# Start-up schedule of the W2 high/low split: staging slots, load order and reloads, and the first two batches on every engine

A Trainium2 kernel in raw Bass, reviewed for correctness before it was run.

## The reference

~~~python
import numpy as np
import jax
import jax.numpy as jnp
def _softmax(x, axis=-1):
    return jax.nn.softmax(x, axis=axis)
def _gelu(x):
    return jax.nn.gelu(x, approximate=True)
def _silu(x):
    return jax.nn.silu(x)
def _sigmoid(x):
    return jax.nn.sigmoid(x)
def _layernorm(x, axis=-1, eps=1e-05):
    m = jnp.mean(x, axis=axis, keepdims=True)
    v = jnp.var(x, axis=axis, keepdims=True)
    return (x - m) / jnp.sqrt(v + eps)
def _scatter_add(tgt, idx, src, axis=0):
    return tgt.at[idx].add(src)
def _segment_sum(src, seg, n):
    return jax.ops.segment_sum(src, seg, n)
kernel_name = 'mk_cond_resid_d4_seqx_r4_4a759b'
def setup_inputs(seed: int=0):
    np.random.seed(seed)
    _w = jnp.asarray
    def _rec_inputs():
        import jax
        import jax.numpy as jnp
        _rk = jax.random.key(seed)
        x = -7.109e-05 + 0.9999 * jax.random.normal(jax.random.fold_in(_rk, 1), (8, 256, 1024), jnp.float32)
        _lenS = 256 - jax.random.randint(jax.random.fold_in(_rk, 7), (8,), 0, max(1, 256 // 4) + 1, jnp.int32)
        _lenS2 = 256 - jax.random.randint(jax.random.fold_in(_rk, 8), (8,), 0, max(1, 256 // 4) + 1, jnp.int32)
        condB_thresholds = jax.random.uniform(jax.random.fold_in(_rk, 11), (8,), jnp.float32, 0.0, 1.82799)
        condB_deltas = jax.random.uniform(jax.random.fold_in(_rk, 12), (8,), jnp.float32, 0.0, 0.0232459)
        condB_zeropoints = jax.random.uniform(jax.random.fold_in(_rk, 13), (8,), jnp.float32, 0.0, 243)
        itok_B_3_7 = jax.random.randint(jax.random.fold_in(_rk, 14), (8,), 3, 8, jnp.int32)
        itok_B_0_2 = jax.random.randint(jax.random.fold_in(_rk, 15), (8,), 0, 3, jnp.int32)
        return (x, condB_thresholds, condB_deltas, condB_zeropoints, itok_B_3_7, itok_B_0_2)
    x, condB_thresholds, condB_deltas, condB_zeropoints, itok_B_3_7, itok_B_0_2 = _rec_inputs()
    def _L0_cond_setup():
        import jax, jax.numpy as jnp
        import numpy as np
        N_LEVELS = 64
        key = jax.random.key(seed)
        k1, k2, k3, k4 = jax.random.split(key, 4)
        x = jax.random.normal(k1, (4, 1024, 1024), dtype=jnp.float32)
        G = 4
        thresholds = jnp.sort(jax.random.uniform(k2, (G,), minval=0.2, maxval=3.0))[::-1].astype(jnp.float32)
        deltas = (jax.random.uniform(k3, (G,)) * 0.02 + 0.005).astype(jnp.float32)
        zero_points = jnp.round(jax.random.uniform(k4, (G,)) * (N_LEVELS - 1)).astype(jnp.float32)
        return {'x': x, 'thresholds': thresholds, 'deltas': deltas, 'zero_points': zero_points}
    _L0_cond_all = _L0_cond_setup()
    _L0_cond_in = {k: v for k, v in _L0_cond_all.items() if k in ()}
    del _L0_cond_all
    def _L1_cond_setup():
        import jax, jax.numpy as jnp
        import numpy as np
        MAX_LORAS, OUT, IN = (8, 1024, 1024)
        B, S = (4, 512)
        key = jax.random.key(seed)
        k1, k2, k3 = jax.random.split(key, 3)
        x = jax.random.normal(k1, (B, S, IN), dtype=jnp.float32)
        weight = jax.random.normal(k2, (MAX_LORAS, OUT, IN), dtype=jnp.float32) * 0.02
        adapter_ids = jax.random.randint(k3, (B,), 0, MAX_LORAS, dtype=jnp.int32)
        return {'x': x, 'weight': weight, 'adapter_ids': adapter_ids}
    _L1_cond_all = _L1_cond_setup()
    _L1_cond_in = {k: v for k, v in _L1_cond_all.items() if k in ('weight',)}
    del _L1_cond_all
    def _L2_cond_setup():
        import jax, jax.numpy as jnp
        import numpy as np
        B, S, D_IN, D_OUT = (4, 512, 1024, 1024)
        R, NUM_LABELERS = (32, 5)
        LORA_SCALING = 16 / 32
        key = jax.random.key(seed)
        k1, k2, k3, k4, k5 = jax.random.split(key, 5)
        x = jax.random.normal(k1, (B, S, D_IN), dtype=jnp.float32)
        labeler_index = jax.random.randint(k2, (B,), 0, NUM_LABELERS, dtype=jnp.int64)
        W = jax.random.normal(k3, (D_OUT, D_IN), dtype=jnp.float32) * 0.02
        lora_A = jax.random.normal(k4, (NUM_LABELERS, D_IN, R), dtype=jnp.float32) * 0.02
        lora_B_w = jax.random.normal(k5, (D_OUT, R), dtype=jnp.float32) * 0.02
        return {'x': x, 'labeler_index': labeler_index, 'W': W, 'lora_A': lora_A, 'lora_B_w': lora_B_w}
    _L2_cond_all = _L2_cond_setup()
    _L2_cond_in = {k: v for k, v in _L2_cond_all.items() if k in ('W', 'lora_A', 'lora_B_w')}
    del _L2_cond_all
    def _L3_cond_setup():
        import jax, jax.numpy as jnp
        import numpy as np
        RANK = 16
        ALPHA = 16.0
        SCALING = ALPHA / RANK
        N_ADAPTERS = 8
        IN_F = 1024
        OUT_F = 1024
        BATCH = 4
        SEQ = 512
        key = jax.random.key(seed)
        kx, ka, kb, ki = jax.random.split(key, 4)
        x = jax.random.normal(kx, (BATCH, SEQ, IN_F), dtype=jnp.float32)
        A = jax.random.normal(ka, (N_ADAPTERS, OUT_F, RANK), dtype=jnp.float32) * 0.02
        B = jax.random.normal(kb, (N_ADAPTERS, RANK, IN_F), dtype=jnp.float32) * 0.02
        adapter_ids = jax.random.randint(ki, (BATCH,), 0, N_ADAPTERS, dtype=jnp.int32)
        return {'x': x, 'A': A, 'B': B, 'adapter_ids': adapter_ids}
    _L3_cond_all = _L3_cond_setup()
    _L3_cond_in = {k: v for k, v in _L3_cond_all.items() if k in ('A', 'B')}
    del _L3_cond_all
    return {'x': x, 'condB_thresholds': condB_thresholds, 'condB_deltas': condB_deltas, 'condB_zeropoints': condB_zeropoints, 'itok_B_3_7': itok_B_3_7, 'itok_B_0_2': itok_B_0_2, 'L1_cond_weight': _L1_cond_in['weight'], 'L2_cond_W': _L2_cond_in['W'], 'L2_cond_lora_A': _L2_cond_in['lora_A'], 'L2_cond_lora_B_w': _L2_cond_in['lora_B_w'], 'L3_cond_A': _L3_cond_in['A'], 'L3_cond_B': _L3_cond_in['B']}
def reference(x, condB_thresholds, condB_deltas, condB_zeropoints, itok_B_3_7, itok_B_0_2, L1_cond_weight, L2_cond_W, L2_cond_lora_A, L2_cond_lora_B_w, L3_cond_A, L3_cond_B):
    import jax
    import jax.numpy as jnp
    def _L0_cond_ref(x, thresholds, deltas, zero_points):
        import jax, jax.numpy as jnp
        import numpy as np
        N_LEVELS = 64
        G = thresholds.shape[0]
        gi = jnp.sum(jnp.abs(x)[..., None] <= thresholds, axis=-1)
        idx = jnp.minimum(gi, G - 1)
        d = deltas[idx]
        zp = zero_points[idx]
        x_quant = jnp.clip(jnp.round(x / d) + zp, 0, N_LEVELS - 1)
        x_dequant = (x_quant - zp) * d
        return jnp.where(gi == G, jnp.float32(0), x_dequant)
    def _L1_cond_ref(x, weight, adapter_ids):
        import jax, jax.numpy as jnp
        import numpy as np
        MAX_LORAS, OUT, IN = (8, 1024, 1024)
        B, S = (4, 512)
        w = weight[adapter_ids]
        return jnp.einsum('bsi,boi->bso', x, w)
    def _L2_cond_ref(x, labeler_index, W, lora_A, lora_B_w):
        import jax, jax.numpy as jnp
        import numpy as np
        B, S, D_IN, D_OUT = (4, 512, 1024, 1024)
        R, NUM_LABELERS = (32, 5)
        LORA_SCALING = 16 / 32
        base = jnp.einsum('bsi,oi->bso', x, W)
        labelers_A = lora_A[labeler_index]
        low = jnp.einsum('bsi,bir->bsr', x, labelers_A)
        delta = jnp.einsum('bsr,or->bso', low, lora_B_w) * LORA_SCALING
        return base + delta
    def _L3_cond_ref(x, A, B, adapter_ids):
        import jax, jax.numpy as jnp
        import numpy as np
        RANK = 16
        ALPHA = 16.0
        SCALING = ALPHA / RANK
        N_ADAPTERS = 8
        IN_F = 1024
        OUT_F = 1024
        BATCH = 4
        SEQ = 512
        B_sel = B[adapter_ids]
        A_sel = A[adapter_ids]
        Bx = jnp.einsum('bni,bri->bnr', x, B_sel)
        out = jnp.einsum('bnr,bor->bno', Bx, A_sel)
        return out * SCALING
    x = x + _L0_cond_ref(x, condB_thresholds, condB_deltas, condB_zeropoints)
    x = x + _L1_cond_ref(x, L1_cond_weight, itok_B_3_7)
    x = x + _L2_cond_ref(x, itok_B_0_2, L2_cond_W, L2_cond_lora_A, L2_cond_lora_B_w)
    x = x + _L3_cond_ref(x, L3_cond_A, L3_cond_B, itok_B_3_7)
    return x
_drawn_inputs = setup_inputs
def setup_inputs(seed=0):
    import zlib
    import numpy as np
    out = dict(_drawn_inputs(seed))
    spreads = {}
    factors = {}
    for name, (base, spread) in spreads.items():
        noise = np.random.default_rng([zlib.crc32(name.encode()), seed]).standard_normal(out[name].shape)
        drawn = base * np.exp(spread * noise) if base else spread * noise
        out[name] = jnp.asarray(drawn.astype(out[name].dtype))
    for name, factor in factors.items():
        out[name] = (out[name] * factor).astype(out[name].dtype)
    return out
~~~

## The kernel before

This version passed the check below.

~~~python
import concourse.bass as bass
from concourse import mybir
from contextlib import ExitStack
def quantised_residual_adapter_stack(nc, x, params, w1, w2t, w2n, b3t, b2n, b2r, a3, la, ids_b, ids_a,
                                     own_rows, low_scale, ident, out, e_dram, g_dram):
    f32, f32r, bf16, i16 = mybir.dt.float32, mybir.dt.float32r, mybir.dt.bfloat16, mybir.dt.int16
    ALU = mybir.AluOpType
    ACT = mybir.ActivationFunctionType
    P = 128
    B, _, UN, KT, _ = x.shape
    T = UN * P
    OT = KT
    G = params.shape[2]
    NA = w1.shape[0]
    NL = la.shape[0]
    R2 = b2n.shape[2]
    R3 = a3.shape[0] // NA
    R = R2 + R3
    D = KT * P
    HALF = KT // 2
    CH = KT * P
    TOP_LEVEL = 63.0
    MAGIC = 1.5 * 2.0 ** 23
    PAIRS = OT // 2
    DH = D // 2
    ACCS = 2 * UN
    BANKS = 2 * UN
    PER = UN * G
    STEPS = B * PER
    DUP = 64
    EH = NA * R2 // P
    LAST = B - 1
    TQ, MK, ST = 4, 2, 4
    ctx = ExitStack()
    with ctx:
        def sb(name, shape, dt=f32):
            return ctx.enter_context(nc.sbuf_tensor(name, shape, dt))
        def pb(name):
            return ctx.enter_context(nc.psum_tensor(name, [P, 512], f32))
        def sem(name):
            return ctx.enter_context(nc.semaphore(name))
        def flat(t, c):
            return t[:, c, :, :].rearrange("p k t -> p (k t)")
        xin = sb("xin", [P, UN, KT, P])
        x1 = sb("x1", [P, UN, KT, P])
        x2h = sb("x2h", [P, UN, KT, P], f32r)
        x2l = sb("x2l", [P, UN, KT, P], f32r)
        outb = sb("outb", [P, UN, D])
        w1b = sb("w1b", [P, OT, D])
        w2h = sb("w2h", [P, KT, D], f32r)
        w2l = sb("w2l", [P, KT, D], f32r)
        ring = sb("ring", [P, ST - 1, D])
        absx = sb("absx", [P, CH])
        tq = sb("tq", [P, TQ, CH])
        uq = sb("uq", [P, 2, CH])
        mask = sb("mask", [P, MK, CH], bf16)
        y = sb("y", [P, CH])
        par = sb("par", [P, 3, G])
        top = sb("top", [P, 8])
        negtop = sb("negtop", [P, 8])
        rdelta = sb("rdelta", [P, G])
        ylow = sb("ylow", [P, G])
        yhigh = sb("yhigh", [P, G])
        magic = sb("magic", [P, 1])
        lscale = sb("lscale", [P, 1])
        ua = sb("ua", [P, D])
        u_hh = sb("u_hh", [P, D], f32r)
        u_hl = sb("u_hl", [P, D], f32r)
        va = sb("va", [P, KT, R2])
        vg = sb("vg", [P, KT, R3])
        v_hl = sb("v_hl", [P, KT, P], f32r)
        low_hc = sb("low_hc", [P, T], f32r)
        low_lh = sb("low_lh", [P, T], f32r)
        eye = sb("eye", [P, P])
        rows = sb("rows", [P, NA])
        b2s = sb("b2s", [P, KT, R2])
        dmask = sb("dmask", [P, NA, R2])
        ycut = uq[:, 1, :]
        stage = [ua[:, :]] + [ring[:, i, :] for i in range(ST - 1)]
        a3s = outb[:, 0, :]
        b2rep = outb[:, 1, :]
        b3s = flat(x1, 1).rearrange("p (k r) -> p k r", k=KT)
        gsb = flat(x1, 1).rearrange("p (a k r) -> p a k r", a=NA, k=KT)
        w2g = w1b
        x2_bank = [pb(f"x2_bank{i}") for i in range(BANKS)]
        acc = [pb(f"acc{i}") for i in range(ACCS)]
        low_bank = x2_bank[2]
        de_bank = acc[2]
        g_bank = acc[0:2]
        e_bank = [acc[2], acc[3], x2_bank[2], x2_bank[3]]
        par_in = sem("par_in")
        x_in = [sem(f"x_in{c}") for c in range(UN)]
        w1_in = [sem(f"w1_in{j}") for j in range(PAIRS)]
        b_in = sem("b_in")
        small_in = sem("small_in")
        w2g_in = [sem(f"w2g_in{j}") for j in range(KT // 2)]
        stage_in = [sem(f"stage_in{c}") for c in range(ST)]
        u_in = sem("u_in")
        v_in = sem("v_in")
        g_out = sem("g_out")
        e_out = sem("e_out")
        store_done = [sem(f"store_done{c}") for c in range(UN)]
        pads = sem("pads")
        par_step = sem("par_step")
        negtop_ready = sem("negtop_ready")
        abs_ready = sem("abs_ready")
        t_ready = sem("t_ready")
        mask_ready = sem("mask_ready")
        u_ready = sem("u_ready")
        clamped = sem("clamped")
        y_ready = sem("y_ready")
        y_cut = sem("y_cut")
        x1_ready = sem("x1_ready")
        w1_ready = sem("w1_ready")
        w1_used = sem("w1_used")
        bank0_done = sem("bank0_done")
        acc_done = sem("acc_done")
        out_ready = sem("out_ready")
        w2_diag = sem("w2_diag")
        x2h_ready = sem("x2h_ready")
        x2l_ready = sem("x2l_ready")
        vh_ready = sem("vh_ready")
        vl_ready = sem("vl_ready")
        uh_ready = sem("uh_ready")
        ul_ready = sem("ul_ready")
        low_done = sem("low_done")
        lowh_ready = sem("lowh_ready")
        lowl_ready = sem("lowl_ready")
        d_done = sem("d_done")
        dmask_ready = sem("dmask_ready")
        g_tiles = sem("g_tiles")
        g_ready = sem("g_ready")
        e_done = sem("e_done")
        e_ready = sem("e_ready")
        w2h_ready = sem("w2h_ready")
        w2l_ready = sem("w2l_ready")
        block = ctx.enter_context(nc.Block())
        def group_of(n):
            return G - 1 - n % G
        def selections(n):
            return n - n // G
        def e_place(e):
            h, half = divmod(e, 2)
            return outb[:, h, half * DH:(half + 1) * DH]
        @block.sync
        def _(sp):
            def load_x(b, c):
                sp.dma_start(xin[:, c, :, :], x[bass.ds(b, 1), :, c, :, :].rearrange("b p k t -> (b p) k t")) \
                    .then_inc(x_in[c], 16)
            def load_w1(a, j):
                sp.dma_start(w1b[:, 2 * j:2 * j + 2, :],
                             w1[bass.ds(a, 1), :, 2 * j:2 * j + 2, :].rearrange("a p j n -> (a p) j n")) \
                    .then_inc(w1_in[j], 16)
            def load_u(a):
                for r in (0, DUP):
                    sp.dma_start(ua[r:r + R2, :], e_dram[bass.ds(a, 1)].rearrange("a r n -> (a r) n")) \
                        .then_inc(u_in, 16)
                    sp.dma_start(ua[r + R2:r + R, :], a3[bass.ds(a * R3, R3), :]).then_inc(u_in, 16)
            def load_v(a, lab):
                sp.dma_start(va[:, :, :], la[bass.ds(lab, 1)].rearrange("a p k r -> (a p) k r")) \
                    .then_inc(v_in, 16)
                sp.dma_start(vg[:, :, :], g_dram[bass.ds(a, 1)].rearrange("a p k r -> (a p) k r")) \
                    .then_inc(v_in, 16)
            def ids_of(b):
                a = sp.value_load(ids_a[0:1, bass.ds(b, 1)], min_val=0, max_val=NA - 1)
                lab = sp.value_load(ids_b[0:1, bass.ds(b, 1)], min_val=0, max_val=NL - 1)
                return a, lab
            def store(b, t):
                sp.wait_ge(out_ready, ACCS * b + 2 * t + 2)
                sp.dma_start(out[bass.ds(b, 1), t].rearrange("b p n -> (b p) n"), outb[:, t, :]) \
                    .then_inc(store_done[t], 16)
            def load_w2g(i):
                sp.dma_start(w2g[:, i:i + 2, :], w2n[i:i + 2].rearrange("i p n -> p i n")).then_inc(w2g_in[i // 2], 16)
            def load_w2(k):
                if k >= ST:
                    sp.wait_ge(w2l_ready, k - ST + 1)
                sp.dma_start(stage[k % ST], w2t[k, :, :]).then_inc(stage_in[k % ST], 16)
            sp.dma_start(par[:, :, :], params[:, :, :]).then_inc(par_in, 16)
            load_x(0, 0)
            for dst, src in ((b3s, b3t), (b2s[:, :, :], b2n), (eye[:, :], ident), (rows[:, :], own_rows)):
                sp.dma_start(dst, src).then_inc(b_in, 16)
            load_w2g(0)
            load_w2g(2)
            for dst, src in ((lscale[:, :], low_scale), (a3s, a3), (b2rep, b2r)):
                sp.dma_start(dst, src).then_inc(small_in, 16)
            load_w2g(4)
            load_x(0, 1)
            load_w2g(6)
            a0, lab0 = ids_of(0)
            for j in range(PAIRS):
                sp.wait_ge(g_tiles, 2 * (j + 1))
                load_w1(a0, j)
                load_w2(j)
            sp.wait_ge(g_ready, 2)
            sp.dma_start(g_dram.rearrange("a p k r -> p a k r"), gsb).then_inc(g_out, 16)
            sp.wait_ge(x1_ready, 1)
            load_x(1, 0)
            load_w2(4)
            load_w2(5)
            sp.wait_ge(g_out, 16)
            load_v(a0, lab0)
            load_w2(6)
            load_w2(7)
            for h in range(EH):
                sp.wait_ge(e_ready, 2 * EH)
                sp.dma_start(e_dram.rearrange("(h a) r n -> h (a r) n", h=EH)[h], outb[:, h, :]).then_inc(e_out, 16)
            sp.wait_ge(e_out, 16 * EH)
            sp.wait_ge(w2l_ready, ST + 1)
            load_u(a0)
            def during(b, first, second):
                a, lab = ids_of(b + 1)
                if not first:
                    store(b - 1, 0)
                    store(b - 1, 1)
                sp.wait_ge(vl_ready, 2 * (b + 1))
                load_v(a, lab)
                sp.wait_ge(x1_ready, UN * b + 2)
                load_x(b + 1, 1)
                for j in range(PAIRS):
                    sp.wait_ge(w1_used, PAIRS * b + j + 1)
                    load_w1(a, j)
                    if j == 0:
                        sp.wait_ge(ul_ready, b + 1)
                        load_u(a)
                if second:
                    sp.wait_ge(x1_ready, UN * (b + 1) + 1)
                    load_x(b + 2, 0)
            during(0, True, True)
            with sp.Fori(1, LAST - 1) as b:
                during(b, False, True)
            during(LAST - 1, False, False)
            store(LAST - 1, 0)
            store(LAST - 1, 1)
            for q in range(ACCS):
                t, h = divmod(q, 2)
                sp.wait_ge(out_ready, ACCS * LAST + q + 1)
                sp.dma_start(out[LAST, t, :, h * DH:(h + 1) * DH], outb[:, t, h * DH:(h + 1) * DH]) \
                    .then_inc(store_done[t], 16)
            for t in range(UN):
                sp.wait_ge(store_done[t], 16 * (B + 1))
        @block.gpsimd
        def _(pool):
            nc.gpsimd.memset(v_hl[:, :, :].bitcast(f32), 0.0).then_inc(pads, 1)
            nc.gpsimd.memset(u_hl[:, :].bitcast(f32), 0.0).then_inc(pads, 1)
            pool.wait_ge(b_in, 64)
            def w2_diagonal(k):
                pool.wait_ge(stage_in[k % ST], 16 * (k // ST + 1))
                diag = stage[k % ST][:, k * P:(k + 1) * P]
                nc.gpsimd.tensor_tensor(diag, diag, eye[:, :], ALU.add).then_inc(w2_diag, 1)
            def w1_diagonal(b, j):
                pool.wait_ge(w1_in[j], 16 * (b + 1))
                diag = w1b[:, 2 * j:2 * j + 2, 0:P]
                nc.gpsimd.tensor_tensor(diag, diag, eye[:, :].unsqueeze(1).to_broadcast([P, 2, P]), ALU.add) \
                    .then_inc(w1_ready, 1)
            for j in range(PAIRS):
                w1_diagonal(0, j)
                w2_diagonal(j)
            for k in range(PAIRS, KT):
                w2_diagonal(k)
            with pool.Fori(1, B) as b:
                for j in range(PAIRS):
                    w1_diagonal(b, j)
        DVE_D, ACT_G = 5, 10
        ACT_E = (12, 13, 13, 14)
        ACT_W2, DVE_W2 = (9, 10, 11, 12, 13, 14, 15, 16), (10, 11, 12, 13, 18, 19, 20, 21)
        ACT_X2, DVE_X2 = (14, 16), (13, 15)
        ACT_V, DVE_V = 14, 15
        ACT_U, DVE_U = 21, 23
        ACT_LOW, DVE_LOW = 26, 27
        ACT_OUT = (30, 30, 31, 32)
        END = STEPS + PER + 1
        @block.scalar
        def _(act):
            def multiple(n):
                c, g = n // G, group_of(n)
                if n % G == 0:
                    act.wait_ge(x_in[c % UN], 16 * (c // UN + 1))
                if n >= TQ:
                    act.wait_ge(clamped, n - TQ + 1)
                nc.scalar.activation(tq[:, n % TQ, :], flat(xin, c % UN), ACT.Identity, bias=magic[:, 0:1],
                                     scale=rdelta[:, g:g + 1]).then_inc(t_ready, 1)
            def exceeds(n):
                c, g = n // G, group_of(n)
                if n % G == 1:
                    if c:
                        act.wait_ge(y_cut, c)
                    nc.scalar.activation(absx[:, :], flat(xin, c % UN), ACT.Abs).then_inc(abs_ready, 1)
                    act.wait_ge(abs_ready, c + 1)
                if n % G:
                    if n == 1:
                        act.wait_ge(negtop_ready, 1)
                    if n > MK:
                        act.wait_ge(y_ready, selections(n - MK))
                    nc.scalar.activation(mask[:, n % MK, :], absx[:, :], ACT.Relu,
                                         bias=negtop[:, g:g + 1], scale=1.0).then_inc(mask_ready, 1)
            def round_x2(c, i):
                b, t = divmod(c, UN)
                if t == 0:
                    act.wait_ge(bank0_done, 2 * b + i + 1)
                else:
                    act.wait_ge(w1_used, PAIRS * b + 2 * i + 2)
                nc.scalar.activation(x2h[:, t, i * HALF:(i + 1) * HALF, :].rearrange("p k t -> p (k t)"),
                                     x2_bank[2 * t + i][:, :], ACT.Copy).then_inc(x2h_ready, 1)
            def round_v(b):
                act.wait_ge(v_in, 32 * (b + 1))
                if b:
                    act.wait_ge(low_done, b)
                else:
                    act.wait_ge(pads, 3)
                nc.scalar.activation(v_hl[:, :, 0:R2], va[:, :, :], ACT.Copy).then_inc(vh_ready, 1)
                nc.scalar.activation(v_hl[:, :, R2:R], vg[:, :, :], ACT.Copy).then_inc(vh_ready, 1)
            def round_u(b, part):
                act.wait_ge(u_in, 64 * (b + 1))
                if b:
                    act.wait_ge(acc_done, ACCS * b)
                if part == 0:
                    nc.scalar.activation(u_hh[:, :], ua[:, :], ACT.Copy).then_inc(uh_ready, 1)
                else:
                    nc.scalar.activation(u_hl[0:DUP, :], ua[0:DUP, :], ACT.Copy).then_inc(uh_ready, 1)
            def round_low(b):
                act.wait_ge(low_done, b + 1)
                if b:
                    act.wait_ge(acc_done, ACCS * b)
                nc.scalar.activation(low_hc[:, :], low_bank[:, 0:T], ACT.Copy, scale=lscale[:, 0:1]) \
                    .then_inc(lowh_ready, 1)
                nc.scalar.activation(low_lh[DUP:P, :], low_bank[0:DUP, 0:T], ACT.Copy,
                                     scale=lscale[0:DUP, 0:1]).then_inc(lowh_ready, 1)
            def finish_out(b, q):
                t, h = divmod(q, 2)
                if h == 0:
                    act.wait_ge(store_done[t], 16 * b)
                act.wait_ge(acc_done, ACCS * b + q + 1)
                nc.scalar.activation(outb[:, t, h * DH:(h + 1) * DH], acc[q][:, :], ACT.Copy).then_inc(out_ready, 1)
            def tables(n):
                if n == ACT_G:
                    act.wait_ge(g_tiles, KT)
                    for i in range(2):
                        nc.scalar.activation(gsb[:, :, i * HALF:(i + 1) * HALF, :],
                                             g_bank[i][:, :].rearrange("p (i a r) -> p a i r", i=HALF, a=NA),
                                             ACT.Copy).then_inc(g_ready, 1)
                if n in ACT_W2:
                    k = ACT_W2.index(n)
                    act.wait_ge(w2_diag, k + 1)
                    nc.scalar.activation(w2h[:, k, :], stage[k % ST], ACT.Copy).then_inc(w2h_ready, 1)
                for e in range(2 * EH):
                    if n == ACT_E[e]:
                        act.wait_ge(e_done, 2 * EH)
                        nc.scalar.activation(e_place(e), e_bank[e][:, :], ACT.Copy).then_inc(e_ready, 1)
            act.wait_ge(par_step, 1)
            nc.scalar.activation(negtop[:, :], top[:, :], ACT.Copy, scale=-1.0).then_inc(negtop_ready, 1)
            act.wait_ge(par_step, 6)
            for n in range(END):
                if n < STEPS:
                    multiple(n)
                if 2 <= n < STEPS + 2:
                    exceeds(n - 2)
                for i in range(2):
                    c, off = divmod(n - ACT_X2[i], G)
                    if off == 0 and 0 <= c < UN * B:
                        round_x2(c, i)
                for b in range(B):
                    s = n - PER * b
                    if s == ACT_V:
                        round_v(b)
                    if s in (ACT_U, ACT_U + 1):
                        round_u(b, s - ACT_U)
                    if s == ACT_LOW:
                        round_low(b)
                    for q in range(ACCS):
                        if s == ACT_OUT[q] and b < LAST:
                            finish_out(b, q)
                tables(n)
            for q in range(ACCS):
                finish_out(LAST, q)
        @block.vector
        def _(dve):
            def value(n):
                g = group_of(n)
                dve.wait_ge(t_ready, n + 1)
                nc.vector.tensor_scalar(tq[:, n % TQ, :], tq[:, n % TQ, :], -MAGIC, par[:, 1, g:g + 1],
                                        ALU.add, ALU.mult).then_inc(u_ready, 1)
            def clamp(n):
                g = group_of(n)
                dve.wait_ge(u_ready, n + 1)
                if n % G == 1 and n >= G:
                    dve.wait_ge(x1_ready, n // G)
                clamped_y = uq[:, n % 2, :] if n % G else y[:, :]
                nc.vector.tensor_scalar(clamped_y, tq[:, n % TQ, :], ylow[:, g:g + 1], yhigh[:, g:g + 1],
                                        ALU.max, ALU.min).then_inc(clamped, 1)
            def await_selection(n):
                if n % G:
                    dve.wait_ge(clamped, n + 1)
                    dve.wait_ge(mask_ready, selections(n))
                    if n > 1:
                        dve.wait_ge(y_ready, selections(n - 1))
            def select(n):
                if n % G:
                    nc.vector.copy_predicated(y[:, :], mask[:, n % MK, :].bitcast(i16), uq[:, n % 2, :]) \
                        .then_inc(y_ready, 1)
            def close_unit(c):
                dve.wait_ge(y_ready, selections(G * c + G - 1))
                nc.vector.scalar_tensor_tensor(ycut, absx[:, :], top[:, G - 1:G], y[:, :],
                                               ALU.is_gt, ALU.mult).then_inc(y_cut, 1)
                dve.wait_ge(y_cut, c + 1)
                if G * (c + 1) < STEPS:
                    clamp(G * (c + 1))
                if c == 1:
                    dve.wait_ge(g_out, 16)
                nc.vector.tensor_tensor(flat(x1, c % UN), flat(xin, c % UN), ycut, ALU.add).then_inc(x1_ready, 1)
            def split_x2(c, i):
                t = c % UN
                dve.wait_ge(x2h_ready, 2 * c + i + 1)
                tiles = slice(i * HALF, (i + 1) * HALF)
                nc.vector.tensor_tensor(x2l[:, t, tiles, :].rearrange("p k t -> p (k t)"), x2_bank[2 * t + i][:, :],
                                        x2h[:, t, tiles, :].rearrange("p k t -> p (k t)").bitcast(f32),
                                        ALU.subtract).then_inc(x2l_ready, 1)
            def split_v(b):
                dve.wait_ge(vh_ready, 2 * (b + 1))
                for src, lo, hi in ((va, 0, R2), (vg, R2, R)):
                    nc.vector.tensor_tensor(v_hl[:, :, DUP + lo:DUP + hi], src[:, :, :],
                                            v_hl[:, :, lo:hi].bitcast(f32), ALU.subtract).then_inc(vl_ready, 1)
            def split_u(b):
                dve.wait_ge(uh_ready, 2 * (b + 1))
                nc.vector.tensor_tensor(u_hl[DUP:P, :], ua[DUP:P, :], u_hh[DUP:P, :].bitcast(f32),
                                        ALU.subtract).then_inc(ul_ready, 1)
            def split_low(b):
                dve.wait_ge(lowh_ready, 2 * (b + 1))
                nc.vector.scalar_tensor_tensor(low_lh[0:DUP, :], low_bank[0:DUP, 0:T], lscale[0:DUP, 0:1],
                                               low_hc[0:DUP, :].bitcast(f32), ALU.mult, ALU.subtract) \
                    .then_inc(lowl_ready, 1)
            def tables(n):
                if n == DVE_D:
                    dve.wait_ge(b_in, 64)
                    dve.wait_ge(d_done, 1)
                    nc.vector.tensor_tensor(dmask[:, :, :],
                                            de_bank[:, 0:R2].unsqueeze(1).to_broadcast([P, NA, R2]),
                                            rows[:, :].unsqueeze(2).to_broadcast([P, NA, R2]), ALU.mult) \
                        .then_inc(dmask_ready, 1)
                if n in DVE_W2:
                    k = DVE_W2.index(n)
                    dve.wait_ge(w2h_ready, k + 1)
                    nc.vector.tensor_tensor(w2l[:, k, :], stage[k % ST], w2h[:, k, :].bitcast(f32),
                                            ALU.subtract).then_inc(w2l_ready, 1)
            nc.vector.memset(magic[:, :], MAGIC).then_inc(pads, 1)
            dve.wait_ge(par_in, 16)
            nc.vector.max(top[:, :], par[:, 0, :]).then_inc(par_step, 1)
            nc.vector.reciprocal(rdelta[:, :], par[:, 1, :]).then_inc(par_step, 1)
            nc.vector.tensor_scalar(ylow[:, :], par[:, 2, :], -1.0, None, ALU.mult).then_inc(par_step, 1)
            nc.vector.tensor_scalar(yhigh[:, :], par[:, 2, :], -1.0, TOP_LEVEL, ALU.mult, ALU.add) \
                .then_inc(par_step, 1)
            dve.wait_ge(par_step, 4)
            nc.vector.tensor_tensor(ylow[:, :], ylow[:, :], par[:, 1, :], ALU.mult).then_inc(par_step, 1)
            nc.vector.tensor_tensor(yhigh[:, :], yhigh[:, :], par[:, 1, :], ALU.mult).then_inc(par_step, 1)
            dve.wait_ge(par_step, 6)
            for n in range(END):
                tables(n)
                for b in range(B):
                    s = n - PER * b
                    if s == DVE_V:
                        split_v(b)
                    if s == DVE_U:
                        split_u(b)
                    if s == DVE_LOW:
                        split_low(b)
                ends_unit = n % G == 1 and G < n < STEPS + G
                if ends_unit:
                    await_selection(n - 2)
                if n < STEPS:
                    value(n)
                if not ends_unit and 2 <= n < STEPS + 2:
                    await_selection(n - 2)
                if not ends_unit and 1 <= n < STEPS + 1:
                    clamp(n - 1)
                for i in range(2):
                    c, off = divmod(n - DVE_X2[i], G)
                    if off == 0 and 0 <= c < UN * B:
                        split_x2(c, i)
                if 2 <= n < STEPS + 2:
                    select(n - 2)
                if ends_unit:
                    close_unit(n // G - 1)
        @block.tensor
        def _(pe):
            def bilinear():
                pe.wait_ge(b_in, 64)
                for k in range(KT):
                    last = nc.tensor.matmul(de_bank[:, 0:R2], b3s[:, k, :], b2s[:, k, :],
                                            start=(k == 0), stop=(k == KT - 1))
                last.then_inc(d_done, 1)
            def adapters_g():
                for i in range(KT):
                    if i % 2 == 0:
                        pe.wait_ge(w2g_in[i // 2], 16)
                    into = g_bank[i // HALF][:, (i % HALF) * P:(i % HALF + 1) * P]
                    nc.tensor.matmul(into, eye[:, :], b3s[:, i, :], start=True, stop=False)
                    for o in range(OT):
                        last = nc.tensor.matmul(into, w2g[:, i, o * P:(o + 1) * P], b3s[:, o, :],
                                                start=False, stop=(o == OT - 1))
                    last.then_inc(g_tiles, 1)
            def adapters_e():
                per = P // R2
                pe.wait_ge(small_in, 48)
                pe.wait_ge(dmask_ready, 1)
                for e in range(2 * EH):
                    h, half = divmod(e, 2)
                    cols = slice(half * DH, (half + 1) * DH)
                    nc.tensor.matmul(e_bank[e][:, :], eye[:, :], b2rep[:, cols], start=True, stop=False)
                    nc.tensor.matmul(e_bank[e][:, :], dmask[:, h * per:(h + 1) * per, :].rearrange("p a r -> p (a r)"),
                                     a3s[:, cols], start=False, stop=True).then_inc(e_done, 1)
            def w1_x1(b, t, tiles):
                for o in tiles:
                    if t == 0 and o % 2 == 0:
                        pe.wait_ge(w1_ready, PAIRS * b + o // 2 + 1)
                    i = o // HALF
                    for k in range(KT):
                        at = (k - o) % KT * P
                        last = nc.tensor.matmul(x2_bank[2 * t + i][:, o % HALF * P:(o % HALF + 1) * P],
                                                w1b[:, o, at:at + P], x1[:, t, k, :],
                                                start=(o % HALF == 0 and k == 0), stop=(k == KT - 1),
                                                skip_group_check=True)
                    if t == 0 and o % HALF == HALF - 1:
                        last.then_inc(bank0_done, 1)
                    if t == 1 and o % 2 == 1:
                        last.then_inc(w1_used, 1)
            def v_x2(tiles):
                for k in tiles:
                    for xs in (x2h, x2l):
                        last = nc.tensor.matmul(low_bank[:, 0:T], v_hl[:, k, :], xs[:, :, k, :],
                                                start=(k == 0 and xs is x2h), stop=(k == KT - 1 and xs is x2l),
                                                skip_group_check=True)
                if tiles[-1] == KT - 1:
                    last.then_inc(low_done, 1)
            HIGH, LOW = ((x2h, w2h), (x2l, w2h)), ((x2h, w2l),)
            ALL = (HIGH[0], LOW[0], HIGH[1])
            def product(t, k, parts=ALL, halves=(0, 1)):
                for xs, w in parts:
                    for h in halves:
                        nc.tensor.matmul(acc[2 * t + h][:, :], xs[:, t, k, :], w[:, k, h * DH:(h + 1) * DH],
                                         start=(k == 0 and xs is x2h and w is w2h), stop=False, skip_group_check=True)
            def u_low(b, q):
                t, h = divmod(q, 2)
                cols = slice(h * DH, (h + 1) * DH)
                cut = slice(t * P, (t + 1) * P)
                if q == 0:
                    pe.wait_ge(ul_ready, b + 1)
                    pe.wait_ge(lowl_ready, b + 1)
                nc.tensor.matmul(acc[q][:, :], low_hc[:, cut], u_hh[:, cols], start=False, stop=False,
                                 skip_group_check=True)
                nc.tensor.matmul(acc[q][:, :], low_lh[:, cut], u_hl[:, cols], start=False, stop=True,
                                 skip_group_check=True).then_inc(acc_done, 1)
            U_AT = 3
            def batch(b, first=False, last=False):
                pe.wait_ge(x1_ready, UN * b + 1)
                if first:
                    w1_x1(b, 0, range(OT))
                else:
                    w1_x1(b, 0, range(U_AT))
                    for q in range(ACCS):
                        u_low(b - 1, q)
                    w1_x1(b, 0, range(U_AT, OT))
                for k in range(KT):
                    if k % HALF == 0:
                        pe.wait_ge(x2l_ready, BANKS * b + k // HALF + 1)
                    if first:
                        if k == 0:
                            pe.wait_ge(g_ready, 2)
                        pe.wait_ge(w2h_ready, k + 1)
                    elif k == 0:
                        pe.wait_ge(out_ready, ACCS * (b - 1) + 2)
                    product(0, k, HIGH if first else ALL)
                if first:
                    for k in range(HALF):
                        pe.wait_ge(w2l_ready, k + 1)
                        product(0, k, LOW)
                    pe.wait_ge(e_ready, 2 * EH)
                pe.wait_ge(x1_ready, UN * b + 2)
                w1_x1(b, 1, range(OT))
                if first:
                    for k in range(HALF, KT):
                        pe.wait_ge(w2l_ready, k + 1)
                        product(0, k, LOW)
                pe.wait_ge(vl_ready, 2 * (b + 1))
                pe.wait_ge(x2l_ready, BANKS * b + 3)
                v_x2(range(HALF))
                if not first:
                    pe.wait_ge(out_ready, ACCS * b)
                early = HALF // 2 if last else HALF
                for k in range(early):
                    product(1, k)
                pe.wait_ge(x2l_ready, BANKS * b + 4)
                v_x2(range(HALF, KT))
                if last:
                    for h in range(2):
                        for k in range(early, KT):
                            product(1, k, ALL, (h,))
                        if h == 0:
                            u_low(b, 0)
                            u_low(b, 1)
                        u_low(b, 2 + h)
                else:
                    for k in range(early, KT):
                        product(1, k)
            bilinear()
            adapters_g()
            adapters_e()
            batch(0, first=True)
            with pe.Fori(1, LAST) as b:
                batch(b)
            batch(LAST, last=True)
def kernel(**inputs):
    import numpy as np
    import concourse.bacc as bacc
    from concourse.bass_utils import run_bass_kernel_spmd
    P = 128
    x = np.asarray(inputs["x"])
    B, T, D = x.shape
    KT = D // P
    w1 = np.asarray(inputs["L1_cond_weight"])
    w2 = np.asarray(inputs["L2_cond_W"])
    la = np.asarray(inputs["L2_cond_lora_A"])
    b2 = np.asarray(inputs["L2_cond_lora_B_w"])
    a3 = np.asarray(inputs["L3_cond_A"])
    b3 = np.asarray(inputs["L3_cond_B"])
    NA, NL, R2, R3 = w1.shape[0], la.shape[0], la.shape[2], a3.shape[2]
    params = np.stack([np.asarray(inputs[n]) for n in
                       ("condB_thresholds", "condB_deltas", "condB_zeropoints")])
    row = np.arange(P)
    arrays = {
        "x": x.reshape(B, T // P, P, KT, P).transpose(0, 4, 1, 3, 2),
        "params": np.broadcast_to(params, (P,) + params.shape),
        "w1": np.stack([np.roll(blocks, -o, axis=3) for o, blocks in enumerate(
            np.split(w1.reshape(NA, KT, P, KT, P).transpose(0, 4, 1, 3, 2), KT, axis=2))], axis=2)
        .reshape(NA, P, KT, D),
        "w2t": w2.T.reshape(KT, P, D),
        "w2n": w2.reshape(KT, P, KT, P).transpose(2, 1, 0, 3).reshape(KT, P, D),
        "b3t": b3.reshape(NA * R3, KT, P).transpose(2, 1, 0),
        "b2n": b2.reshape(KT, P, R2).transpose(1, 0, 2),
        "b2r": np.tile(b2.T, (P // R2, 1)),
        "a3": a3.transpose(0, 2, 1).reshape(NA * R3, D),
        "la": la.reshape(NL, KT, P, R2).transpose(0, 2, 1, 3),
        "ids_b": np.asarray(inputs["itok_B_0_2"]).reshape(1, B),
        "ids_a": np.asarray(inputs["itok_B_3_7"]).reshape(1, B),
        "own_rows": (row[:, None] // R3 == np.arange(NA)).astype(np.float32),
        "ident": np.eye(P, dtype=np.float32),
        "low_scale": np.where(row % 64 < R2, 0.5, 1.0).astype(np.float32)[:, None],
    }
    arrays = {n: np.ascontiguousarray(a) for n, a in arrays.items()}
    nc = bacc.Bacc("TRN2", target_bir_lowering=False, num_devices=1)
    args = {n: nc.dram_tensor(n, a.shape, mybir.dt.from_np(a.dtype), kind="ExternalInput").ap()
            for n, a in arrays.items()}
    args["out"] = nc.dram_tensor("out", (B, T // P, P, D), mybir.dt.float32, kind="ExternalOutput").ap()
    args["e_dram"] = nc.dram_tensor("e_dram", (NA, R2, D), mybir.dt.float32, kind="Internal").ap()
    args["g_dram"] = nc.dram_tensor("g_dram", (NA, P, KT, R3), mybir.dt.float32, kind="Internal").ap()
    quantised_residual_adapter_stack(nc, **args)
    r = run_bass_kernel_spmd(nc, [arrays], core_ids=[0])
    return np.ascontiguousarray(np.asarray(r.results[0]["out"]).reshape(B, T, D))
~~~

## The change

The first batch should no longer stall on the low parts of W2. The high parts of all eight W2 blocks are made first, passing quickly through four staging slots. Blocks 4 to 7 are then loaded a second time so their low parts can be formed later, while batch 1's W1 loads are under way. The tensor engine finishes the remaining low products of batch 0 partly at the end of that batch and partly inside the start of batch 1, just before the adapter products that close the accumulation. Batch 1 is therefore peeled out of the loops on Pool and PE, and its loads on SP, already outside the loop, are written out by hand.

~~~diff
--- before.py
+++ after.py
@@ -75,9 +75,9 @@
         rows = sb("rows", [P, NA])
         b2s = sb("b2s", [P, KT, R2])
         dmask = sb("dmask", [P, NA, R2])
         ycut = uq[:, 1, :]
-        stage = [ua[:, :]] + [ring[:, i, :] for i in range(ST - 1)]
+        stage = [ring[:, i, :] for i in range(ST - 1)] + [ua[:, :]]
         a3s = outb[:, 0, :]
         b2rep = outb[:, 1, :]
         b3s = flat(x1, 1).rearrange("p (k r) -> p k r", k=KT)
         gsb = flat(x1, 1).rearrange("p (a k r) -> p a k r", a=NA, k=KT)
@@ -138,8 +138,12 @@
         def group_of(n):
             return G - 1 - n % G
         def selections(n):
             return n - n // G
+        W2_BLOCK = (4, 5, 6, 7, 0, 1, 2, 3, 4, 5, 6, 7)
+        W2_PLACE = (0, 1, 2, 3, 0, 1, 2, 3, 0, 1, 2, 0)
+        W2_REST = (3, 0, 1, 2, 4, 5, 6, 7)
+        REST_SOON = 5
         def e_place(e):
             h, half = divmod(e, 2)
             return outb[:, h, half * DH:(half + 1) * DH]
         @block.sync
@@ -170,12 +174,14 @@
                 sp.dma_start(out[bass.ds(b, 1), t].rearrange("b p n -> (b p) n"), outb[:, t, :]) \
                     .then_inc(store_done[t], 16)
             def load_w2g(i):
                 sp.dma_start(w2g[:, i:i + 2, :], w2n[i:i + 2].rearrange("i p n -> p i n")).then_inc(w2g_in[i // 2], 16)
-            def load_w2(k):
-                if k >= ST:
-                    sp.wait_ge(w2l_ready, k - ST + 1)
-                sp.dma_start(stage[k % ST], w2t[k, :, :]).then_inc(stage_in[k % ST], 16)
+            def load_w2(i):
+                if ST <= i < KT:
+                    sp.wait_ge(w2h_ready, i - ST + 1)
+                elif i >= KT:
+                    sp.wait_ge(w2l_ready, i - KT + 2)
+                sp.dma_start(stage[W2_PLACE[i]], w2t[W2_BLOCK[i], :, :]).then_inc(stage_in[W2_PLACE[i]], 16)
             sp.dma_start(par[:, :, :], params[:, :, :]).then_inc(par_in, 16)
             load_x(0, 0)
             for dst, src in ((b3s, b3t), (b2s[:, :, :], b2n), (eye[:, :], ident), (rows[:, :], own_rows)):
                 sp.dma_start(dst, src).then_inc(b_in, 16)
@@ -203,16 +209,30 @@
             load_w2(7)
             for h in range(EH):
                 sp.wait_ge(e_ready, 2 * EH)
                 sp.dma_start(e_dram.rearrange("(h a) r n -> h (a r) n", h=EH)[h], outb[:, h, :]).then_inc(e_out, 16)
+            sp.wait_ge(x1_ready, 2)
+            load_x(1, 1)
             sp.wait_ge(e_out, 16 * EH)
-            sp.wait_ge(w2l_ready, ST + 1)
+            sp.wait_ge(w2l_ready, 1)
             load_u(a0)
-            def during(b, first, second):
+            a1, lab1 = ids_of(1)
+            for j in range(PAIRS):
+                sp.wait_ge(w1_used, j + 1)
+                load_w1(a1, j)
+                if j < PAIRS - 1:
+                    load_w2(KT + j)
+            sp.wait_ge(vl_ready, 2)
+            load_v(a1, lab1)
+            load_w2(KT + PAIRS - 1)
+            sp.wait_ge(ul_ready, 1)
+            load_u(a1)
+            sp.wait_ge(x1_ready, UN + 1)
+            load_x(2, 0)
+            def during(b, second):
                 a, lab = ids_of(b + 1)
-                if not first:
-                    store(b - 1, 0)
-                    store(b - 1, 1)
+                store(b - 1, 0)
+                store(b - 1, 1)
                 sp.wait_ge(vl_ready, 2 * (b + 1))
                 load_v(a, lab)
                 sp.wait_ge(x1_ready, UN * b + 2)
                 load_x(b + 1, 1)
@@ -224,12 +244,11 @@
                         load_u(a)
                 if second:
                     sp.wait_ge(x1_ready, UN * (b + 1) + 1)
                     load_x(b + 2, 0)
-            during(0, True, True)
             with sp.Fori(1, LAST - 1) as b:
-                during(b, False, True)
-            during(LAST - 1, False, False)
+                during(b, True)
+            during(LAST - 1, False)
             store(LAST - 1, 0)
             store(LAST - 1, 1)
             for q in range(ACCS):
                 t, h = divmod(q, 2)
@@ -242,11 +261,11 @@
         def _(pool):
             nc.gpsimd.memset(v_hl[:, :, :].bitcast(f32), 0.0).then_inc(pads, 1)
             nc.gpsimd.memset(u_hl[:, :].bitcast(f32), 0.0).then_inc(pads, 1)
             pool.wait_ge(b_in, 64)
-            def w2_diagonal(k):
-                pool.wait_ge(stage_in[k % ST], 16 * (k // ST + 1))
-                diag = stage[k % ST][:, k * P:(k + 1) * P]
+            def w2_diagonal(i):
+                pool.wait_ge(stage_in[W2_PLACE[i]], 16 * W2_PLACE[:i + 1].count(W2_PLACE[i]))
+                diag = stage[W2_PLACE[i]][:, W2_BLOCK[i] * P:(W2_BLOCK[i] + 1) * P]
                 nc.gpsimd.tensor_tensor(diag, diag, eye[:, :], ALU.add).then_inc(w2_diag, 1)
             def w1_diagonal(b, j):
                 pool.wait_ge(w1_in[j], 16 * (b + 1))
                 diag = w1b[:, 2 * j:2 * j + 2, 0:P]
@@ -254,17 +273,22 @@
                     .then_inc(w1_ready, 1)
             for j in range(PAIRS):
                 w1_diagonal(0, j)
                 w2_diagonal(j)
-            for k in range(PAIRS, KT):
-                w2_diagonal(k)
-            with pool.Fori(1, B) as b:
+            for i in range(PAIRS, KT):
+                w2_diagonal(i)
+            for j in range(PAIRS):
+                w1_diagonal(1, j)
+                if j < PAIRS - 1:
+                    w2_diagonal(KT + j)
+            w2_diagonal(KT + PAIRS - 1)
+            with pool.Fori(2, B) as b:
                 for j in range(PAIRS):
                     w1_diagonal(b, j)
         DVE_D, ACT_G = 5, 10
         ACT_E = (12, 13, 13, 14)
-        ACT_W2, DVE_W2 = (9, 10, 11, 12, 13, 14, 15, 16), (10, 11, 12, 13, 18, 19, 20, 21)
-        ACT_X2, DVE_X2 = (14, 16), (13, 15)
+        ACT_W2, DVE_W2 = 9, (18, 19, 20, 21, 22, 26, 26, 27)
+        X2_AT = ((14, 16), (12, 14)) + ((13, 15),) * (UN * B - 2)
         ACT_V, DVE_V = 14, 15
         ACT_U, DVE_U = 21, 23
         ACT_LOW, DVE_LOW = 26, 27
         ACT_OUT = (30, 30, 31, 32)
@@ -337,12 +361,12 @@
                     for i in range(2):
                         nc.scalar.activation(gsb[:, :, i * HALF:(i + 1) * HALF, :],
                                              g_bank[i][:, :].rearrange("p (i a r) -> p a i r", i=HALF, a=NA),
                                              ACT.Copy).then_inc(g_ready, 1)
-                if n in ACT_W2:
-                    k = ACT_W2.index(n)
-                    act.wait_ge(w2_diag, k + 1)
-                    nc.scalar.activation(w2h[:, k, :], stage[k % ST], ACT.Copy).then_inc(w2h_ready, 1)
+                if ACT_W2 <= n < ACT_W2 + KT:
+                    i = n - ACT_W2
+                    act.wait_ge(w2_diag, i + 1)
+                    nc.scalar.activation(w2h[:, W2_BLOCK[i], :], stage[W2_PLACE[i]], ACT.Copy).then_inc(w2h_ready, 1)
                 for e in range(2 * EH):
                     if n == ACT_E[e]:
                         act.wait_ge(e_done, 2 * EH)
                         nc.scalar.activation(e_place(e), e_bank[e][:, :], ACT.Copy).then_inc(e_ready, 1)
@@ -354,11 +378,11 @@
                     multiple(n)
                 if 2 <= n < STEPS + 2:
                     exceeds(n - 2)
                 for i in range(2):
-                    c, off = divmod(n - ACT_X2[i], G)
-                    if off == 0 and 0 <= c < UN * B:
-                        round_x2(c, i)
+                    for c in range(UN * B):
+                        if n == G * c + X2_AT[c][i] + 1:
+                            round_x2(c, i)
                 for b in range(B):
                     s = n - PER * b
                     if s == ACT_V:
                         round_v(b)
@@ -435,13 +459,15 @@
                     nc.vector.tensor_tensor(dmask[:, :, :],
                                             de_bank[:, 0:R2].unsqueeze(1).to_broadcast([P, NA, R2]),
                                             rows[:, :].unsqueeze(2).to_broadcast([P, NA, R2]), ALU.mult) \
                         .then_inc(dmask_ready, 1)
-                if n in DVE_W2:
-                    k = DVE_W2.index(n)
-                    dve.wait_ge(w2h_ready, k + 1)
-                    nc.vector.tensor_tensor(w2l[:, k, :], stage[k % ST], w2h[:, k, :].bitcast(f32),
-                                            ALU.subtract).then_inc(w2l_ready, 1)
+                for at, k in zip(DVE_W2, W2_REST):
+                    if n == at:
+                        i = len(W2_BLOCK) - 1 - W2_BLOCK[::-1].index(k)
+                        dve.wait_ge(w2h_ready, W2_BLOCK.index(k) + 1)
+                        dve.wait_ge(w2_diag, i + 1)
+                        nc.vector.tensor_tensor(w2l[:, k, :], stage[W2_PLACE[i]], w2h[:, k, :].bitcast(f32),
+                                                ALU.subtract).then_inc(w2l_ready, 1)
             nc.vector.memset(magic[:, :], MAGIC).then_inc(pads, 1)
             dve.wait_ge(par_in, 16)
             nc.vector.max(top[:, :], par[:, 0, :]).then_inc(par_step, 1)
             nc.vector.reciprocal(rdelta[:, :], par[:, 1, :]).then_inc(par_step, 1)
@@ -471,11 +497,11 @@
                     await_selection(n - 2)
                 if not ends_unit and 1 <= n < STEPS + 1:
                     clamp(n - 1)
                 for i in range(2):
-                    c, off = divmod(n - DVE_X2[i], G)
-                    if off == 0 and 0 <= c < UN * B:
-                        split_x2(c, i)
+                    for c in range(UN * B):
+                        if n == G * c + X2_AT[c][i]:
+                            split_x2(c, i)
                 if 2 <= n < STEPS + 2:
                     select(n - 2)
                 if ends_unit:
                     close_unit(n // G - 1)
@@ -547,67 +573,86 @@
                 nc.tensor.matmul(acc[q][:, :], low_hc[:, cut], u_hh[:, cols], start=False, stop=False,
                                  skip_group_check=True)
                 nc.tensor.matmul(acc[q][:, :], low_lh[:, cut], u_hl[:, cols], start=False, stop=True,
                                  skip_group_check=True).then_inc(acc_done, 1)
-            U_AT = 3
-            def batch(b, first=False, last=False):
+            def rest(t, order):
+                for i in order:
+                    pe.wait_ge(w2l_ready, i + 1)
+                    product(t, W2_REST[i], LOW)
+            def start_batch(b, u_at, second=False):
                 pe.wait_ge(x1_ready, UN * b + 1)
-                if first:
-                    w1_x1(b, 0, range(OT))
-                else:
-                    w1_x1(b, 0, range(U_AT))
-                    for q in range(ACCS):
-                        u_low(b - 1, q)
-                    w1_x1(b, 0, range(U_AT, OT))
-                for k in range(KT):
-                    if k % HALF == 0:
-                        pe.wait_ge(x2l_ready, BANKS * b + k // HALF + 1)
-                    if first:
-                        if k == 0:
-                            pe.wait_ge(g_ready, 2)
-                        pe.wait_ge(w2h_ready, k + 1)
-                    elif k == 0:
-                        pe.wait_ge(out_ready, ACCS * (b - 1) + 2)
-                    product(0, k, HIGH if first else ALL)
-                if first:
-                    for k in range(HALF):
-                        pe.wait_ge(w2l_ready, k + 1)
-                        product(0, k, LOW)
-                    pe.wait_ge(e_ready, 2 * EH)
+                w1_x1(b, 0, range(u_at))
+                for t in range(UN):
+                    if second:
+                        rest(t, range(REST_SOON, KT))
+                    u_low(b - 1, 2 * t)
+                    u_low(b - 1, 2 * t + 1)
+                w1_x1(b, 0, range(u_at, OT))
+            def w2_x2(b):
+                pe.wait_ge(x2l_ready, BANKS * b + 1)
+                pe.wait_ge(out_ready, ACCS * (b - 1) + 2)
+                for k in range(HALF):
+                    product(0, k)
+                pe.wait_ge(x2l_ready, BANKS * b + 2)
+                for k in range(HALF, KT):
+                    product(0, k)
+            def second_unit(b, parts=ALL, first=False, early=HALF):
                 pe.wait_ge(x1_ready, UN * b + 2)
                 w1_x1(b, 1, range(OT))
-                if first:
-                    for k in range(HALF, KT):
-                        pe.wait_ge(w2l_ready, k + 1)
-                        product(0, k, LOW)
                 pe.wait_ge(vl_ready, 2 * (b + 1))
                 pe.wait_ge(x2l_ready, BANKS * b + 3)
                 v_x2(range(HALF))
                 if not first:
                     pe.wait_ge(out_ready, ACCS * b)
-                early = HALF // 2 if last else HALF
                 for k in range(early):
-                    product(1, k)
+                    product(1, k, parts)
                 pe.wait_ge(x2l_ready, BANKS * b + 4)
                 v_x2(range(HALF, KT))
-                if last:
-                    for h in range(2):
-                        for k in range(early, KT):
-                            product(1, k, ALL, (h,))
-                        if h == 0:
-                            u_low(b, 0)
-                            u_low(b, 1)
-                        u_low(b, 2 + h)
-                else:
+            def first_batch():
+                pe.wait_ge(x1_ready, 1)
+                w1_x1(0, 0, range(OT))
+                pe.wait_ge(g_ready, 2)
+                for k in (0, 1, 2, 4, 5, 6, 7, 3):
+                    if k in (0, HALF):
+                        pe.wait_ge(x2l_ready, k // HALF + 1)
+                    pe.wait_ge(w2h_ready, W2_BLOCK.index(k) + 1)
+                    product(0, k, HIGH)
+                pe.wait_ge(e_ready, 2 * EH)
+                second_unit(0, HIGH, first=True)
+                for k in range(HALF, KT):
+                    product(1, k, HIGH)
+                for t in range(UN):
+                    rest(t, range(REST_SOON))
+            def batch(b):
+                start_batch(b, 3)
+                w2_x2(b)
+                second_unit(b)
+                for k in range(HALF, KT):
+                    product(1, k)
+            def last_batch():
+                early = HALF // 2
+                start_batch(LAST, 3)
+                w2_x2(LAST)
+                second_unit(LAST, early=early)
+                for h in range(2):
                     for k in range(early, KT):
-                        product(1, k)
+                        product(1, k, ALL, (h,))
+                    if h == 0:
+                        u_low(LAST, 0)
+                        u_low(LAST, 1)
+                    u_low(LAST, 2 + h)
             bilinear()
             adapters_g()
             adapters_e()
-            batch(0, first=True)
-            with pe.Fori(1, LAST) as b:
+            first_batch()
+            start_batch(1, 6, second=True)
+            w2_x2(1)
+            second_unit(1)
+            for k in range(HALF, KT):
+                product(1, k)
+            with pe.Fori(2, LAST) as b:
                 batch(b)
-            batch(LAST, last=True)
+            last_batch()
 def kernel(**inputs):
     import numpy as np
     import concourse.bacc as bacc
     from concourse.bass_utils import run_bass_kernel_spmd
~~~

## The check

The check is the build for the chip, then a run in the instruction-level simulator with its race detector on. The run must end, and the outputs must be finite and agree with the reference within bounds. The ways it can end:

A. it passes
B. a data race: two accesses to the same memory (SBUF, PSUM or DRAM) that nothing orders, a PSUM bank conflict among them
C. a semaphore race: a wait that different increments can meet, or an increment or clear that is not ordered with a wait and can change what the wait sees
D. deadlock or hang: instructions wait on each other for ever, whether the build finds the cycle, the simulator stops, or the run times out
E. NaN or inf turns up in an output or on the way
F. wrong values: finite, but they differ from the reference by more than the check allows
G. a read of memory that was never written or still holds another tile's data, or an access out of bounds
H. the build refuses the kernel: no space, an operand or instruction that the hardware rules do not allow, or a check of the builder such as low-precision accumulation
I. the chip stops the program with an error

## The review, before the run

Sizes: B=8, UN=2, KT=8, G=8, PAIRS=4, ST=4, PER=16.

**Staging slots.** Loads 0..11 carry blocks 4,5,6,7,0,1,2,3,4,5,6,7 into places 0,1,2,3,0,1,2,3,0,1,2,0.
- Loads 4..7 wait `w2h_ready` >= 1..4. ACT copies in index order and is the only later reader of loads 0..3, so this is safe.
- Load 8 (place 0, holding block 0) waits `w2l_ready` >= 2. The split order is 3,0,1,2,4,5,6,7, so block 0 is split by then. Loads 9 and 10 wait 3 and 4, for blocks 1 and 2. Load 11 waits 5, for block 4 in place 0.
- Place 3 is `ua`. Its last user is block 3, the first split, so `wait_ge(w2l_ready, 1)` before `load_u(a0)` is enough.
- `stage_in[0]` is waited at 16, 32, 48 and 64, and each load is issued only after the previous count was consumed. No increments mix.
- The reload gets the diagonal again through `w2_diagonal(i)`, and DVE waits `w2_diag` >= i+1. So `w2l` subtracts from the same values that gave `w2h`.

**Unwritten rows.** `round_u` reads all 128 rows of `ua`, while `load_u` fills only 96. Blocks 7 and 3 have already filled the whole tile. The extra rows meet zero columns of `v_hl`.

**Cross-engine order, batch 0.**
- DVE 14 needs ACT 15 (`bank0_done` 1), and DVE 16 needs ACT 17.
- DVE 18 needs `w2h_ready` 8, from ACT 16.
- DVE 20 needs ACT 21, which needs `w1_used` 2. PE gets there after `x2l_ready` 2 (DVE 16), `w2h_ready` 8, `e_ready` 4 and `x1_ready` 2 (DVE 17).
- DVE 22 needs `w2_diag` 9. Pool first needs `w1_in[0]` at 32, so SP needs `w1_used` 1 and then `w2l_ready` 2 (DVE 19). No cycle.
- DVE 26 and 27 need `w2_diag` 10, 11 and 12. Load 11 needs `w2l_ready` 5 (DVE 22) and `vl_ready` 2 (DVE 15), behind SP's waits for `w1_used` up to 4.
- ACT 24 needs `x_in[1]` at 32. `load_x(1, 1)` is now issued after `x1_ready` 2, ahead of every W1 wait.
- ACT 30 waits `acc_done` 2. PE needs `w2l_ready` 8 and `lowl_ready` 1, both from DVE 27, and DVE 29 waits only for ACT 30's earlier `round_x2`.

**Least trusted place: the late low products.** `rest(t, range(REST_SOON, KT))` reads batch 0's `x2h` for blocks 5, 6, 7 after `w1_x1(1, 0, range(6))` has raised `bank0_done` to 3.
- That count lets ACT overwrite `x2h[:, 0, 0:4]`. The late reads touch only k = 5..7, and blocks 3,0,1,2,4 were consumed at the end of `first_batch`.
- `x2h[:, 0, 4:8]` is overwritten only after `bank0_done` 4, raised at o=7, behind both `rest` calls in PE order.
- `x2h[:, 1]` waits for `w1_used` 6, later still.

**PSUM.**
- `acc[0:2]` held G, released by `g_ready` 2. `acc[2:4]` and `x2_bank[2:4]` held E, released by `e_ready` 4.
- k=0 comes first in (0,1,2,4,5,6,7,3), so `start` falls on the first product. LOW never sets `start`, because `w is w2h` is false.
- Each of the eight blocks gets HIGH once and LOW once for both units.
- While ACT drains `acc[0]` and `acc[1]`, PE writes `acc[2:4]`, and later W1 output to `x2_bank[1]`. Reuse of `acc[0:2]` waits `out_ready` 2.
- `low_bank` is rewritten only after `lowl_ready` 1, waited in `u_low(0, 0)`.

**E staging.** `finish_out(0, 0)` overwrites `outb`, from which E is stored. SP waits `e_out` 32 before `load_u(a0)`, and ACT waits the resulting `u_in` 64 before reaching that write.

**Peeled trips.** SP performs every load of the old `during(0)` by hand. Loops 1..5 plus `during(6)` then load batches 2..7 and store 0..5. Pool runs batches 0 and 1, then 2..7. PE runs 0, 1, then 2..6, then 7. Totals are unchanged.

**X2_AT.** DVE steps 14,16,20,22,29,31,… keep the `x2h_ready` order, with ACT one step later. The last, 136, is below END=145.

**Numerics.** Only the fp32 summation order changes.

A 91%, B 3%, C 1%, D 2%, E 0.5%, F 1%, G 0.5%, H 0.5%, I 0.5%.

Forecast: A

## The result

The version passed the check. It also gave the right result on a Trainium2 chip.

## Which parts matter

Each of these was run through the same check:

- the change without its part at lines 174 to 231 (from `def load_w2(k):`) of the kernel before: deadlocked ("DeadlockException: Deadlock detected! / simulate(): machine quiescent with 23 timeline(s) still parked — deadlock: /   core 0 I-121: parked on SemWait { wait: SyncWait { sync_type: semaphore, id: 156, ant_name: Some("w2l_ready"), wait_mode: sem_ge_imm, wait_value: Some(1), wait_reg: None }, receive_overhead_ns: 0 }")
- the change without its part at lines 551 to 609 (from `U_AT = 3`) of the kernel before: failed with a data race ("RaceCondition: Single-core race (core 0) / READ(w2h) without proper synchronization with prior op WRITE(w2h) which is Activation instruction #47, but this READ is only synchronized with Activation instructions through #46. / Prior Instruction I-641 : ACT Activation wait:S[w2_diag]>=7 out=[dt.float32r@w2h_set+2048:[[8192, 128], [1, 1024]]] in=[dt.float32@ring_set+2048:[[3072, 128], [1, 1024]], 0, 1, 0] func=ActivationFunctionType.Copy  update:S[w2h_ready]++1")

## Why

The change holds because every consumer of a W2 block was moved to the new load order together with its producer. The two runs with a part left out show what happens otherwise.

**Releasing a staging slot.** Loads 4 to 7 now wait `sp.wait_ge(w2h_ready, i - ST + 1)`, that is, for ACT's copy of the slot's earlier block. DVE no longer reads loads 0 to 3, because blocks 4 to 7 are split from their second load.

The first split, block 3 at DVE step 18, waits `W2_BLOCK.index(k) + 1` = 8 copies. With the old SP text, `load_w2(4)` waits `w2l_ready` >= 1, the value in the deadlock report. By code order the ring is this:
- SP stands at load 4 and waits for DVE step 18.
- DVE stands at step 14, where `value(14)` waits `t_ready` 15 from ACT step 14.
- ACT stands at step 13, where it waits `w2_diag` 5.
- Pool needs load 4 to raise that count.

The report confirms the parked wait; the rest of the ring is read from the code.

**PE's wait per block.** Block k is copy number `W2_BLOCK.index(k)`, counted from 0, and PE waits `pe.wait_ge(w2h_ready, W2_BLOCK.index(k) + 1)`. With the old PE text the wait is k+1, and the detector reports a race. The write it names waits `w2_diag` >= 7 and starts at `w2h` offset 2048. That is index 6, block 2.

Counting ACT's instructions up to step 15 gives 1 negation, 16 multiples, 2 absolute values, 12 masks, 2 G copies, 6 W2 copies, 4 E copies and 2 V copies. `round_x2(0, 0)` is therefore #46 and the copy of block 2 is #47. PE's `x2l_ready` 1 orders it behind #46, which happens to cover blocks 0 and 1 (ACT steps 13 and 14). Block 2 is the first one left open.

**Reloads.** Loads 8 to 11 wait `w2l_ready` 2, 3, 4 and 5. These are the splits of block 0, block 1, block 2 and reloaded block 4, the last users of places 0, 1, 2 and 0. Place 3 is `ua` and takes none of these reloads, so `sp.wait_ge(w2l_ready, 1)` before `load_u(a0)` suffices. Leaving `ua` as place 0 would send loads 8 and 11 into the tile that holds U (not run). Pool adds the identity again on each reload. Without it `w2l` would carry −1 on the diagonals of blocks 4 to 7 (not run).

**Late low products.** `rest(t, range(REST_SOON, KT))` reads batch 0's `x2h` for blocks 5, 6 and 7 after `w1_x1(b, 0, range(u_at))` with `u_at` = 6. By then `bank0_done` is 3, which lets ACT overwrite only k = 0 to 3 of unit 0. The count of 4 is raised at o = 7, behind both `rest` calls in PE order. Unit 1 needs `w1_used` 6, raised later still. A `REST_SOON` small enough to leave one of blocks 3, 0, 1, 2 for later would lose that order (not run).

**Accumulation.** The sums in `acc` stay open across W1 products of the next batch, but those write other banks. LOW never sets `start`, and each block gets HIGH and LOW once per unit.

**Not settled.** Parts outside the two removed ranges were not tested alone. No timing is shown, so whether the stall shrank is open.

## On a chip

This version also gave the right result on a Trainium2 chip, so the pass is not the simulator's alone. What stays open is whether other timings on the chip would meet a gap that neither run did. The Trainium skill's page "PSUM — Partial Sum Buffer" says that two engines collide when they access one bank and quadrant at the same time, and the code answers this with semaphore waits such as `out_ready` and `x2l_ready`.

## The review in hindsight

The forecast was right. Two steps decided it: the slot table, with loads 4 to 7 tied to `w2h_ready` and ACT as "the only later reader of loads 0..3", and the trace of `bank0_done` 3 against 4 around the late low products. The first is the place where the deadlock appears when the old SP text is put back.

There is one real gap. The review treats `w2h_ready` on PE only as a final count of 8 in the deadlock trace. It does not match each block's wait, `W2_BLOCK.index(k) + 1`, with the reordered copies. That line is what the race in the second removed-part run turns on, and checking every k against its index in `W2_BLOCK` (0, 1, 2 against 4, 5, 6 and so on) would have closed it.

## What to carry to other kernels

When blocks are reordered in a pipeline, a count of k + 1 need no longer mean "block k is ready". Recompute every wait on the semaphore from the block's position in the new order, on every engine. When a later stage is postponed, recheck what releases its staging slots: a slot that waits for the postponed stage can starve the very loads which that stage needs. A wait that covers some blocks through another semaphore proves nothing for the next one.
